# Earlier squaring, scaling and splitting of the first two second-layer expert weights, between the query pass and the output pass

A Trainium2 kernel in raw Bass, reviewed for correctness before it was run.

## The reference

~~~python
import numpy as np
import jax
import jax.numpy as jnp
def _softmax(x, axis=-1):
    return jax.nn.softmax(x, axis=axis)
def _gelu(x):
    return jax.nn.gelu(x, approximate=True)
def _silu(x):
    return jax.nn.silu(x)
def _sigmoid(x):
    return jax.nn.sigmoid(x)
def _layernorm(x, axis=-1, eps=1e-05):
    m = jnp.mean(x, axis=axis, keepdims=True)
    v = jnp.var(x, axis=axis, keepdims=True)
    return (x - m) / jnp.sqrt(v + eps)
def _scatter_add(tgt, idx, src, axis=0):
    return tgt.at[idx].add(src)
def _segment_sum(src, seg, n):
    return jax.ops.segment_sum(src, seg, n)
kernel_name = 'mk_xattn_ffn_d1_seqx_r4_397407'
def setup_inputs(seed: int=0):
    np.random.seed(seed)
    _w = jnp.asarray
    def _rec_inputs():
        import jax
        import jax.numpy as jnp
        _rk = jax.random.key(seed)
        x = -0.0003929 + 0.9999 * jax.random.normal(jax.random.fold_in(_rk, 1), (4, 512, 256), jnp.float32)
        _lenS = 512 - jax.random.randint(jax.random.fold_in(_rk, 7), (4,), 0, max(1, 512 // 4) + 1, jnp.int32)
        _lenS2 = 512 - jax.random.randint(jax.random.fold_in(_rk, 8), (4,), 0, max(1, 512 // 4) + 1, jnp.int32)
        _ctx_1024P = jax.random.normal(jax.random.fold_in(_rk, 11), (4, 16, 256), jnp.float32)
        _ctx_1024c = jax.random.dirichlet(jax.random.fold_in(_rk, 511), 0.3 * jnp.ones((16,), jnp.float32), (4, 512))
        _ctx_1024t = jnp.einsum('bsk,bkd->bsd', _ctx_1024c, _ctx_1024P)
        _ctx_1024t = _ctx_1024t * jax.lax.rsqrt(jnp.mean(jnp.square(_ctx_1024t)) + 1e-12) * 0.953939
        ctx_1024 = 2.81802e-05 + 1.00001 * (_ctx_1024t + 0.3 * jax.random.normal(jax.random.fold_in(_rk, 611), (4, 512, 256), jnp.float32))
        _validS = jnp.arange(512)[None, :] < _lenS[:, None]
        _validS2 = jnp.arange(512)[None, :] < _lenS2[:, None]
        _causal = jnp.tril(jnp.ones((512, 512), dtype=bool))
        mask_BxS2_ff1 = jnp.where(jnp.ones((4, 512), dtype=bool), 1.0, 0.0).astype(jnp.float32)
        return (x, ctx_1024, mask_BxS2_ff1)
    x, ctx_1024, mask_BxS2_ff1 = _rec_inputs()
    def _L0_xattn_setup():
        import jax, jax.numpy as jnp
        import numpy as np
        D_MODEL = 256
        HEADS = 16
        DEPTH = D_MODEL // HEADS
        B, S = (4, 1024)
        EPS_K = 1e-06
        EPS_LN = 1e-06
        def _layernorm(x, g, b):
            m = jnp.mean(x, axis=-1, keepdims=True)
            var = jnp.var(x, axis=-1, keepdims=True)
            return (x - m) * jax.lax.rsqrt(var + EPS_LN) * g + b
        def _split_heads(x):
            bsz, sl, _ = x.shape
            return x.reshape(bsz, sl, HEADS, DEPTH).transpose(0, 2, 1, 3)
        key = jax.random.key(seed)
        ks = jax.random.split(key, 8)
        lecun = 1.0 / np.sqrt(D_MODEL)
        glorot = np.sqrt(2.0 / (D_MODEL + D_MODEL))
        return {'q': jax.random.normal(ks[0], (B, S, D_MODEL), jnp.float32), 'k': jax.random.normal(ks[1], (B, S, D_MODEL), jnp.float32), 'v': jax.random.normal(ks[2], (B, S, D_MODEL), jnp.float32), 'mask': jnp.ones((B, S), jnp.float32), 'wq': jax.random.normal(ks[3], (D_MODEL, D_MODEL), jnp.float32) * lecun, 'wk': jax.random.normal(ks[4], (D_MODEL, D_MODEL), jnp.float32) * lecun, 'wv': jax.random.normal(ks[5], (D_MODEL, D_MODEL), jnp.float32) * lecun, 'ln_gamma': jnp.ones((D_MODEL,), jnp.float32), 'ln_beta': jnp.zeros((D_MODEL,), jnp.float32), 'dense_w': jax.random.normal(ks[6], (D_MODEL, D_MODEL), jnp.float32) * glorot, 'dense_b': jnp.zeros((D_MODEL,), jnp.float32)}
    _L0_xattn_all = _L0_xattn_setup()
    _L0_xattn_in = {k: v for k, v in _L0_xattn_all.items() if k in ('wq', 'wk', 'wv', 'ln_gamma', 'ln_beta', 'dense_w', 'dense_b')}
    del _L0_xattn_all
    def _L0_ffn_setup():
        import jax, jax.numpy as jnp
        import numpy as np
        D_MODEL = 256
        NUM_EXPERTS = 8
        TOP_K = 2
        key = jax.random.key(seed)
        k_x, k_g, k_w1, k_w2 = jax.random.split(key, 4)
        B, S, D, E = (4, 512, D_MODEL, NUM_EXPERTS)
        s_in = 1.0 / np.sqrt(D)
        s_hid = 1.0 / np.sqrt(4 * D)
        return {'x': jax.random.normal(k_x, (B, S, D), dtype=jnp.float32), 'gate_w': jax.random.uniform(k_g, (E, D), jnp.float32, -s_in, s_in), 'w1': jax.random.uniform(k_w1, (E, 4 * D, D), jnp.float32, -s_in, s_in), 'w2': jax.random.uniform(k_w2, (E, D, 4 * D), jnp.float32, -s_hid, s_hid)}
    _L0_ffn_all = _L0_ffn_setup()
    _L0_ffn_in = {k: v for k, v in _L0_ffn_all.items() if k in ('gate_w', 'w1', 'w2')}
    del _L0_ffn_all
    return {'x': x, 'ctx_1024': ctx_1024, 'mask_BxS2_ff1': mask_BxS2_ff1, 'L0_xattn_wq': _L0_xattn_in['wq'], 'L0_xattn_wk': _L0_xattn_in['wk'], 'L0_xattn_wv': _L0_xattn_in['wv'], 'L0_xattn_ln_gamma': _L0_xattn_in['ln_gamma'], 'L0_xattn_ln_beta': _L0_xattn_in['ln_beta'], 'L0_xattn_dense_w': _L0_xattn_in['dense_w'], 'L0_xattn_dense_b': _L0_xattn_in['dense_b'], 'L0_ffn_gate_w': _L0_ffn_in['gate_w'], 'L0_ffn_w1': _L0_ffn_in['w1'], 'L0_ffn_w2': _L0_ffn_in['w2']}
def reference(x, ctx_1024, mask_BxS2_ff1, L0_xattn_wq, L0_xattn_wk, L0_xattn_wv, L0_xattn_ln_gamma, L0_xattn_ln_beta, L0_xattn_dense_w, L0_xattn_dense_b, L0_ffn_gate_w, L0_ffn_w1, L0_ffn_w2):
    import jax
    import jax.numpy as jnp
    def _L0_xattn_ref(q, k, v, mask, wq, wk, wv, ln_gamma, ln_beta, dense_w, dense_b):
        import jax, jax.numpy as jnp
        import numpy as np
        D_MODEL = 256
        HEADS = 16
        DEPTH = D_MODEL // HEADS
        B, S = (4, 1024)
        EPS_K = 1e-06
        EPS_LN = 1e-06
        def _layernorm(x, g, b):
            m = jnp.mean(x, axis=-1, keepdims=True)
            var = jnp.var(x, axis=-1, keepdims=True)
            return (x - m) * jax.lax.rsqrt(var + EPS_LN) * g + b
        def _split_heads(x):
            bsz, sl, _ = x.shape
            return x.reshape(bsz, sl, HEADS, DEPTH).transpose(0, 2, 1, 3)
        bsz = q.shape[0]
        em = mask[:, None, :, None]
        qh = _split_heads(_layernorm(q @ wq, ln_gamma, ln_beta))
        kh = _split_heads(_layernorm(k @ wk, ln_gamma, ln_beta))
        vh = _split_heads(_layernorm(v @ wv, ln_gamma, ln_beta))
        q_prime = jax.nn.relu(qh) + EPS_K
        k_prime = (jax.nn.relu(kh) + EPS_K) * em
        vh = vh * em
        kv = jnp.einsum('bhnd,bhne->bhde', k_prime, vh)
        z = 1.0 / (jnp.einsum('bhnd,bhd->bhn', q_prime, k_prime.sum(axis=-2)) + EPS_K)
        att = jnp.einsum('bhnd,bhde,bhn->bhne', q_prime, kv, z)
        att = att.reshape(bsz, -1, D_MODEL)
        out = att @ dense_w + dense_b
        return _layernorm(out, ln_gamma, ln_beta)
    def _L0_ffn_ref(x, gate_w, w1, w2):
        import jax, jax.numpy as jnp
        import numpy as np
        D_MODEL = 256
        NUM_EXPERTS = 8
        TOP_K = 2
        gate_logits = jnp.einsum('bsd,ed->bse', x, gate_w)
        top_v, top_i = jax.lax.top_k(gate_logits, TOP_K)
        gates = jax.nn.softmax(top_v, axis=-1)
        combine = jnp.sum(jax.nn.one_hot(top_i, NUM_EXPERTS, dtype=x.dtype) * gates[..., None], axis=-2)
        out = jnp.zeros_like(x)
        for e in range(NUM_EXPERTS):
            h = jax.nn.relu(jnp.einsum('bsd,fd->bsf', x, w1[e]))
            y = jnp.einsum('bsf,df->bsd', h, w2[e])
            out = out + combine[..., e, None] * y
        return out
    x = x + _L0_xattn_ref(_layernorm(x, axis=-1), ctx_1024, ctx_1024, mask_BxS2_ff1, L0_xattn_wq, L0_xattn_wk, L0_xattn_wv, L0_xattn_ln_gamma, L0_xattn_ln_beta, L0_xattn_dense_w, L0_xattn_dense_b)
    x = x + _L0_ffn_ref(_layernorm(x, axis=-1), L0_ffn_gate_w, L0_ffn_w1, L0_ffn_w2)
    return x
_drawn_inputs = setup_inputs
def setup_inputs(seed=0):
    import zlib
    import numpy as np
    out = dict(_drawn_inputs(seed))
    spreads = {'L0_xattn_ln_gamma': (1.0, 0.2),
     'L0_xattn_ln_beta': (0.0, 0.1),
     'L0_xattn_dense_b': (0.0, 0.1)}
    factors = {}
    for name, (base, spread) in spreads.items():
        noise = np.random.default_rng([zlib.crc32(name.encode()), seed]).standard_normal(out[name].shape)
        drawn = base * np.exp(spread * noise) if base else spread * noise
        out[name] = jnp.asarray(drawn.astype(out[name].dtype))
    for name, factor in factors.items():
        out[name] = (out[name] * factor).astype(out[name].dtype)
    return out
~~~

## The kernel before

This version passed the check below.

Parts that the change does not touch are left out, as marked.

~~~python
from contextlib import ExitStack
import concourse.bass as bass
import numpy as np
from concourse import mybir
F32 = mybir.dt.float32
F16 = mybir.dt.float16
BF16 = mybir.dt.bfloat16
I32 = mybir.dt.int32
U32 = mybir.dt.uint32
ALU = mybir.AluOpType
ACT = mybir.ActivationFunctionType
AX = mybir.AxisListType
P = 128
B, S, D = 4, 512, 256
N = B * S
DC = D // P
H, DH = 16, 16
HPC = P // DH
E, F, TOPK = 8, 1024, 2
FC = F // P
NT = N // P
NH = S // H
NLT = P // NH
TPB = S // P
ST = N * TOPK // P + E - 1
UNIT = D * F // P
VA = P + 2
KVW = P + HPC
NORM1, NORM2 = 2.0 ** 11, 2.0 ** 15
GATE_UP = 2.0 ** 12
PAD = N
EPS_IN, EPS_LN, EPS_K = 1e-5, 1e-6, 1e-6
CONSTS = {}
# ... lines 34 to 39 left out
CW = _at
# ... lines 41 to 61 left out
def build(nc, xq, xr, ctxT, maskT, wq, wkv, wd, gamma, beta, gbT, bd, gw, w1, w2, consts, out):
    x2_rows = nc.dram_tensor("x2_rows", [N + P, 2 * D], F16).ap()
    with ExitStack() as stack:
        def sb(name, shape, dt=F32):
            return stack.enter_context(nc.sbuf_tensor(name, shape, dt))
        def sem(name):
            return stack.enter_context(nc.semaphore(name))
        bank = [stack.enter_context(nc.psum_tensor(f"bank{i}", [P, 512], F32)) for i in range(8)]
        w_sb = sb("w_sb", [P, 2 * E + 1, UNIT])
        wq_sb = sb("wq_sb", [P, DC, D])
        wkv_sb = sb("wkv_sb", [P, DC, 2 * D])
# ... lines 73 to 114 left out
        def place(k):
            return w_sb[:, k + 1:k + 3].rearrange("p a (t d) -> p (a t) d", d=D)
        xq_sb = place(E + 2)
        att_sb = place(E + 4)
# ... lines 119 to 133 left out
        def carve(*shape):
            size = int(np.prod(shape))
            a = carved[0]
            carved[0] += size
# ... lines 138 to 159 left out
        load = carve(TOPK * NT * 3 // 2).bitcast(F16).rearrange("p (k a) -> p k a", a=3)
        used = work[:, :, :, :].rearrange("p i a d -> p (i a d)").bitcast(F16)
        pairs = TOPK * NT * ST
        in_tile = used[:, 0:pairs].rearrange("p (k s) -> p k s", s=ST)
        carry = used[:, pairs:4 * pairs].rearrange("p (k a s) -> p k a s", a=3, s=ST)
        in_row = x_sb[:, 0:TOPK * NT * P // (2 * D), :].rearrange("p t d -> p (t d)").bitcast(F16).rearrange(
            "p (k r) -> p k r", r=P)
        exp_f = carve(ST)
        exp_i = carve(ST).bitcast(I32)
        slot_f = carve(ST)
        slot_row = carve(ST).bitcast(U32)
        slot_gate = carve(ST)
        slot_scale = carve(ST)
        def lent(a, n, dt=F16):
            return x_sb[:, a:a + 2 * n].rearrange("p (u n) d -> p u (n d)", u=2).bitcast(dt)
        hT_sb, xg_sb, gT_sb, y_sb = lent(0, 2), lent(8, 1), lent(10, 1), lent(12, 1, F32)
        hidden_sb = x_sb[:, 4:8, :].rearrange("p a b -> p (a b)")
        row_sb = sb("row_sb", [P, 2, 1], U32)
        grow_sb = sb("grow_sb", [P, 2, 1], U32)
        zero_sb = sb("zero_sb", [P, D])
        kv_ps, kvacc_ps = bank[0:4], bank[4:6]
        xT_ps, q_ps, qT_ps, att_ps = bank[6], (bank[7], bank[2]), bank[0], bank[1]
        aT_ps, o_ps, x2T_ps, lg_ps = bank[4], (bank[5], bank[1]), bank[2], bank[3]
        within_ps, total_ps, slots_ps = bank[6], bank[7], bank[0]
        h_ps, hT_ps, gT_ps, y_ps = bank[0:2], bank[2:4], bank[4][:, :].bitcast(F16), bank[5:7]
        total_sq = {(0, E): bank[3], (E, 2 * E - 2): bank[6], (2 * E - 2, 2 * E): bank[3]}
        consts_in, wkv_in, ctx_in, x_in = sem("consts_in"), sem("wkv_in"), [sem(f"ctx_in{i}") for i in range(4)], sem("x_in")
        small_in, late_in = sem("small_in"), sem("late_in")
        w1_in, w2_in = [sem(f"w1_in{i}") for i in range(2)], [sem(f"w2_in{i}") for i in range(E)]
        sq_done, sqsum_done, root_done, pow_done, clamp_done, inv_done, scale_done = (
            sem(n) for n in ("sq_done", "sqsum_done", "root_done", "pow_done", "clamp_done", "inv_done", "scale_done"))
        scaled_done = sem("scaled_done")
        whi_done, wlo_done, ident16_done = sem("whi_done"), sem("wlo_done"), sem("ident16_done")
        kv_done, kvstat_1, kvstat_2, kvmv_1, kvmv_2, kvstd_done, kvrs_done, kvnmr_done = (
            sem(n) for n in ("kv_done", "kvstat_1", "kvstat_2", "kvmv_1", "kvmv_2", "kvstd_done", "kvrs_done", "kvnmr_done"))
        kn_done, vn_done, kvgamma_done, kvbeta_done = (sem(n) for n in ("kn_done", "vn_done", "kvgamma_done", "kvbeta_done"))
        kp_done, va_done, vmask_done, acc_done, mask2_done = (sem(n) for n in ("kp_done", "va_done", "vmask_done", "acc_done", "mask2_done"))
        acc_copied = sem("acc_copied")
        kvbd_done, kvsum_done, kvg_done, vsc_done, vgb_done = (
            sem(n) for n in ("kvbd_done", "kvsum_done", "kvg_done", "vsc_done", "vgb_done"))
        xb_done = sem("xb_done")
        xq_in, xstat_done, xmv_done, xmvcopy_done, xstd_done, xrs_done = (
            sem(n) for n in ("xq_in", "xstat_done", "xmv_done", "xmvcopy_done", "xstd_done", "xrs_done"))
        spread_in = [sem(f"spread_in{i}") for i in range(B)]
        xn_done, xTps_done, xT_done, q_done, qn_done, relu_q = (
            sem(n) for n in ("xn_done", "xTps_done", "xT_done", "q_done", "qn_done", "relu_q"))
        qTps_done, qpT_done, attps_done, den_done, z_done, att_done = (
            sem(n) for n in ("qTps_done", "qpT_done", "attps_done", "den_done", "z_done", "att_done"))
        head_done = sem("head_done")
        aTps_done, aT_done, o_done, on_done, ogamma_done, og_done = (
            sem(n) for n in ("aTps_done", "aT_done", "o_done", "on_done", "ogamma_done", "og_done"))
# ... lines 211 to 231 left out
        hhi_done, hlo_done, yps_done, y_done, added, grow_first = (
            sem(n) for n in ("hhi_done", "hlo_done", "yps_done", "y_done", "added", "grow_first"))
        LAG2, LAG3 = 6, 8
        SMALL, LATE = 3, 5
        def wait(eng, s, count):
            if not isinstance(count, int) or count > 0:
                eng.wait_ge(s, count)
        def plain(eng, *needs):
# ... lines 240 to 242 left out
        def live(t, n):
            return not isinstance(t, int) or 0 <= t < n
        def col(t):
            return bass.DynSlice(t, 1)
        def behind(t, u, k):
            return t - k, (u - k) % TPB
        def batch_of(t, u):
            return t // TPB if isinstance(t, int) else (t - u) // TPB
        def unit(k):
            return w_sb[:, col(k + 1)].rearrange("p a n -> p (a n)")
        def split(k):
            both = w_sb[:, col(k)].rearrange("p a n -> p (a n)").bitcast(F16)
            return both[:, 0:UNIT], both[:, UNIT:2 * UNIT]
        HALF = UNIT // 2
        CONV2, CONV3 = 3, 9
        SQ3 = CONV3 - 2
        SPLIT = 2 * (2 * E - 2)
# ... lines 260 to 286 left out
        def _(sp):
# ... lines 288 to 317 left out
            for e in (0, 1):
                sp.dma_start(unit(E + e), w2[:, e]).then_inc(w2_in[e], 16)
            sp.wait_ge(bias_step, 5)
            for i in range(3):
                sp.dma_start(bias_rows[i:i + 1, :], bd_parts[:, i]).then_inc(bias_in, 16)
            for b in range(B):
                if b == B - 1:
                    sp.wait_ge(xTps_done, NT)
                    for e in (2, 3):
                        sp.dma_start(unit(E + e), w2[:, e]).then_inc(w2_in[e], 16)
                spread(b)
            for b in range(B):
                sp.wait_ge(spread_in[b], 16 * NLT)
            for e in (4, 5):
                sp.dma_start(unit(E + e), w2[:, e]).then_inc(w2_in[e], 16)
            def step(t, u):
                s, us = t - 4, u
# ... lines 335 to 338 left out
                if live(s, NT):
                    wait(sp, x2lo_done, s + 1)
                    sp.dma_start(x2_rows[bass.DynSlice(s * P, P), :], x2p_sb[:, us]).then_inc(x2_stored[us], 16)
                if isinstance(t, int) and t == NT + 1:
                    sp.wait_ge(head_done, NT)
                    for e in (6, 7):
                        sp.dma_start(unit(E + e), w2[:, e]).then_inc(w2_in[e], 16)
            pass23(sp, step, LAG3)
        @block.tensor
        def _(pe):
            def transpose(dst, src, chunks, done, eye=ident):
                for c in range(chunks):
                    last = nc.tensor.transpose(dst[:, c * P:(c + 1) * P], src[:, c * P:(c + 1) * P], eye)
                last.then_inc(done, 1)
            def add_squares(a, b):
                pe.wait_ge(sq_done, b + 1)
                nc.tensor.matmul(total_sq[a, b][:, 0:b - a], const("ones"), w_sq[:, a:b],
                                 start=True, stop=True).then_inc(sqsum_done, 1)
            pe.wait_ge(wkv_in, 16)
            def step1(t, u):
                if live(t, NT):
                    wait(pe, ctx_in[u], 16 * ((t - u) // TPB + 1) if isinstance(t, int) else (t - u) * (16 // TPB) + 16)
                    wait(pe, vn_done, t - (TPB - 1))
                    for c in range(DC):
# ... lines 363 to 379 left out
            def step2(t, u):
# ... lines 381 to 386 left out
                if live(s, NT):
                    if isinstance(s, int) and s == 1:
                        pe.wait_ge(vn_done, NT)
                    wait(pe, xT_done, s + 1)
                    wait(pe, qn_done, s - 1)
                    for c in range(DC):
                        last = nc.tensor.matmul(q_ps[us][:, 0:D], xT_sb[:, us, c * P:(c + 1) * P], wq_sb[:, c, :],
                                                start=(c == 0), stop=(c == DC - 1))
                    last.then_inc(q_done, 1)
                s, us = t - 5, (u - 5) % 2
                if live(s, NT):
                    b = s // TPB
                    wait(pe, kvbd_done, (b + 1) * DC)
                    wait(pe, kvsum_done, (b + 1) * DC)
                    wait(pe, qpT_done, s + 1)
                    wait(pe, att_done, s)
                    batch = kvbd[:, col(b)].rearrange("p a c n -> p (a c) n")
                    for c in range(DC):
                        last = nc.tensor.matmul(att_ps[:, c * KVW:(c + 1) * KVW], qpT_sb[:, us, c * P:(c + 1) * P],
                                                batch[:, c, :], start=True, stop=True)
                    last.then_inc(attps_done, 1)
                if live(t, NT):
                    wait(pe, xn_done, t + 1)
                    wait(pe, xT_done, t)
                    transpose(xT_ps, xn_sb[:, u], DC, xTps_done)
                if isinstance(t, int) and t == CONV2 - 1:
                    add_squares(0, E)
            pass23(pe, step2, LAG2)
            pe.wait_ge(kvbd_done, DC * B)
            pe.wait_ge(ones16_done, 1)
            pe.wait_ge(bias_in, 16 * 3)
            def step3(t, u):
                s, us = t - 6, u
                if live(s, NT):
                    wait(pe, x2_done, s + 1)
                    wait(pe, x2T_done, s)
                    transpose(x2T_ps, x2_sb[:, us], DC, x2Tps_done)
                if live(t, NT):
                    wait(pe, head_done, t + 1)
                    wait(pe, aT_done, t)
                    transpose(aT_ps, head_sb[:, u], DC, aTps_done)
                s, us = t - 7, (u - 7) % 2
                if live(s, NT):
                    wait(pe, x2T_done, s + 1)
                    wait(pe, topi_done, s)
                    for c in range(DC):
                        last = nc.tensor.matmul(lg_ps[:, 0:E], x2T_sb[:, us, c * P:(c + 1) * P], gw_sb[:, c, :],
                                                start=(c == 0), stop=(c == DC - 1))
                    last.then_inc(lgps_done, 1)
                s, us = t - 1, (u - 1) % 2
                if live(s, NT):
                    wait(pe, aT_done, s + 1)
                    wait(pe, on_done, s - 1)
                    for c in range(DC):
                        nc.tensor.matmul(o_ps[us][:, 0:D], aT_sb[:, us, c * P:(c + 1) * P], wd_sb[:, c, :],
                                         start=(c == 0), stop=False)
                    nc.tensor.matmul(o_ps[us][:, 0:D], ones16[:, :], bias_rows[:, :],
                                     start=False, stop=True).then_inc(o_done, 1)
                if isinstance(t, int) and t == CONV3 - 1:
                    add_squares(E, 2 * E - 2)
            pass23(pe, step3, LAG3)
            pe.wait_ge(chosen_done, 1)
            flat = chosen[:, :, :].rearrange("p t e -> p (t e)")
            nc.tensor.matmul(within_ps[:, 0:NT * E], const("tri"), flat, start=True, stop=True).then_inc(within_done, 1)
            nc.tensor.matmul(total_ps[:, 0:NT * E], const("ones"), flat, start=True, stop=True).then_inc(total_done, 1)
            add_squares(2 * E - 2, 2 * E)
            for k in range(TOPK * NT):
                if k % NT == 0:
                    pe.wait_ge(spread_done, k // NT + 1)
                last = nc.tensor.matmul(slots_ps[:, 0:3 * ST], in_row[:, k, :], carry[:, k].rearrange("p a s -> p (a s)"),
                                        start=(k == 0), stop=(k == TOPK * NT - 1))
            last.then_inc(slots_done, 1)
            pe.wait_ge(exp_done, 1)
            pe.wait_ge(slot_done, 1)
            pe.wait_ge(ident16_done, 1)
            pe.wait_ge(wlo_done, 2 * E)
            def rows_T(j, par):
                wait(pe, gathered[par], (j - par) * 8 + 16)
                wait(pe, gT_done, j)
                transpose(gT_ps, xg_sb[:, par], 2 * DC, gTps_done, ident16[:, :])
            def expert(j, layer):
                e = pe.value_load(exp_i[0:1, col(j)], min_val=0, max_val=E - 1)
                return split(layer * E + e)
            def products(dst, parts, first, last):
                (s_hi, s_lo), (m_hi, m_lo) = parts
# ... lines 472 to 506 left out
            layer1(0, 0)
            pe.wait_ge(wlo_done, SPLIT + 2)
            pass4(pe, step4)
        @block.scalar
        def _(act):
            def norm(dst, src, r, m, done):
                nc.scalar.activation(dst, src, ACT.Identity, bias=m, scale=r).then_inc(done, 1)
            def root(k, s, us, eps):
                wait(act, mv_done[k], s + 1)
                nc.scalar.activation(std[k][:, us], mv[k][:, us, 1:2], ACT.Sqrt, bias=const(eps)).then_inc(std_done[k], 1)
            def sum_squares(k, before, need, count, dst=squares):
                plain(act, (need, count), (sq_done, before))
                nc.scalar.activation(dst, unit(k), ACT.Square, accum_out=w_sq[:, col(k)]).then_inc(sq_done, 1)
            def roots(a, b, parts):
                act.wait_ge(sqsum_done, parts)
                nc.scalar.activation(w_root[:, a:b], total_sq[a, b][:, 0:b - a], ACT.Sqrt).then_inc(root_done, 1)
            def leading(k, half, count, scaled=False):
                a, b = half * HALF, (half + 1) * HALF
                if scaled:
                    plain(act, (scaled_done, (count + 1) // 2))
                    nc.scalar.copy(split(k)[0][:, a:b], unit(k)[:, a:b]).then_inc(whi_done, 1)
                else:
                    plain(act, (wlo_done, count - half))
                    nc.scalar.activation(split(k)[0][:, a:b], unit(k)[:, a:b], ACT.Copy,
                                         scale=w_scale[:, col(k)]).then_inc(whi_done, 1)
            act.wait_ge(consts_in, 16)
            def step1(t, u):
# ... lines 534 to 550 left out
                s, us = t - 3, (u - 3) % TPB
                if live(s, NT) and us == TPB - 1:
                    wait(act, acc_done, s + 1)
                    wait(act, kvbd_done, batch_of(s, us) * DC)
                    for c in range(DC):
                        nc.scalar.copy(kvacc_sb[:, c], kvacc_ps[c][:, 0:VA]).then_inc(acc_copied, 1)
                e, odd = (t - u) // 2 + u // 2, u // 2
                if u % 2 == 0 and live(e - 2, E - 1):
                    sum_squares(e - 2, (t - u - 2) // 2 + odd, w1_in[odd], (e - odd) * 16)
                if live(t, NT):
                    a, b = u % 2 * HALF, (u % 2 + 1) * HALF
                    act.dma_start(unit(e)[:, a:b], w1[:, col(e)].rearrange("p a n -> p (a n)")[:, a:b]).then_inc(w1_in[odd], 16)
            pass1(act, step1)
# ... lines 564 to 566 left out
            def step2(t, u):
                s, us = t - 1, (u - 1) % 2
                if live(s, NT):
                    wait(act, xTps_done, s + 1)
                    nc.scalar.copy(xT_sb[:, us], xT_ps[:, 0:D]).then_inc(xT_done, 1)
                s, us = t - 3, (u - 3) % 2
                if live(s, NT):
                    wait(act, nmr_done["q"], s + 1)
                    norm(qn_sb[:, us], q_ps[us][:, 0:D], rs["q"][:, us], nmr["q"][:, us], qn_done)
                s, us = t - 4, u
                if live(s, NT):
                    wait(act, qTps_done, s + 1)
                    wait(act, qpT_done, s - 1)
                    for c in range(DC):
                        nc.scalar.activation(qr_sb[:, us, c * P:(c + 1) * P], qT_ps[:, c * P:(c + 1) * P], ACT.Relu,
                                             bias=gbT_sb[:, 1, c:c + 1], scale=gbT_sb[:, 0, c:c + 1]).then_inc(relu_q, 1)
                s, us = t - 2, u
                if live(s, NT):
                    root("q", s, us, "eps_ln")
                if isinstance(t, int) and t == CONV2 - 1:
                    sum_squares(E - 1, E, w1_in[1], 16 * E, w_sb[:, 0])
                    roots(0, E, 1)
                if isinstance(t, int) and t == CONV2:
                    act.wait_ge(scale_done, 1)
                i, half = t - CONV2, (u - CONV2) % 2
                if live(i, 2 * E):
                    leading((i - half) // 2, half, i, scaled=half == 1)
            pass23(act, step2, LAG2)
            act.wait_ge(wlo_done, 2 * E)
            for e in range(4):
                sum_squares(E + e, E + e + 1, w2_in[e], 16, w_sb[:, E])
            def step3(t, u):
                s, us = t - 1, (u - 1) % 2
                if live(s, NT):
                    wait(act, aTps_done, s + 1)
                    nc.scalar.copy(aT_sb[:, us], aT_ps[:, 0:D]).then_inc(aT_done, 1)
                s, us = t - 3, (u - 3) % 2
                if live(s, NT):
                    wait(act, nmr_done["o"], s + 1)
                    norm(on_sb[:, us], o_ps[us][:, 0:D], rs["o"][:, us], nmr["o"][:, us], on_done)
                s, us = t - 6, u
                if live(s, NT):
                    wait(act, x2_done, s + 1)
                    wait(act, x2_stored[us], (s - us) * 8)
                    nc.scalar.copy(x2p_sb[:, us, 0:D], x2_sb[:, us]).then_inc(x2hi_done, 1)
                    wait(act, x2Tps_done, s + 1)
                    wait(act, lgps_done, s - 1)
                    nc.scalar.copy(x2T_sb[:, us], x2T_ps[:, 0:D]).then_inc(x2T_done, 1)
                s, us = t - 2, u
                if live(s, NT):
                    root("o", s, us, "eps_ln")
                s, us = t - 4, u
                if live(s, NT):
                    root("r", s, us, "eps_in")
                if isinstance(t, int) and SQ3 <= t < CONV3:
                    e = 4 + t - SQ3
                    sum_squares(E + e, E + e + 1, w2_in[e], 16)
                if isinstance(t, int) and t == CONV3 - 1:
                    roots(E, 2 * E - 2, 2)
                    act.wait_ge(scale_done, 2)
                i, half = t - CONV3, (u - CONV3) % 2
                if live(i, 2 * E - 4):
                    leading(E + (i - half) // 2, half, 2 * E + i)
            pass23(act, step3, LAG3)
            act.wait_ge(gdiff_done, 1)
            nc.scalar.activation(gdiff[:, 1], gdiff[:, 0], ACT.Exp).then_inc(gexp_done, 1)
            act.wait_ge(wlo_done, SPLIT)
            for e in (E - 2, E - 1):
                sum_squares(E + e, E + e + 1, w2_in[e], 16, w_sb[:, 2 * E - 2])
            roots(2 * E - 2, 2 * E, 3)
            act.wait_ge(scale_done, 3)
            for i, k in enumerate((2 * E - 2, 2 * E - 1)):
                nc.scalar.activation(unit(k), unit(k), ACT.Copy, scale=w_scale[:, k:k + 1]).then_inc(scaled_done, 1)
                act.wait_ge(scaled_done, E + i + 1)
                act.wait_ge(wlo_done, SPLIT + i)
                nc.scalar.copy(split(k)[0], unit(k)).then_inc(whi_done, 1)
            act.wait_ge(slots_done, 1)
            act.wait_ge(gate_done, 1)
            def step4(j, par):
                for half in range(2):
                    wait(act, hps_done, j * 2 + half + 1)
                    if live(j - 1, ST):
                        wait(act, hTps_done, (j - 1) * 2 + half + 1)
                    nc.scalar.activation(hidden_sb[:, half * 512:(half + 1) * 512], h_ps[half][:, :], ACT.Relu).then_inc(relu_done, 1)
                for half in range(2):
                    wait(act, hTps_done, j * 2 + half + 1)
                    if live(j - 1, ST):
                        wait(act, yps_done, j)
                    nc.scalar.copy(hT_sb[:, 0, half * 512:(half + 1) * 512], hT_ps[half][:, :]).then_inc(hhi_done, 1)
                if live(j - 1, ST):
                    gated(j - 1, 1 - par)
            def gated(j, par):
                wait(act, yps_done, j + 1)
                wait(act, added, (j - 1) * 16)
                nc.scalar.mul(y_sb[:, par], y_ps[par][:, 0:D], slot_gate[:, col(j)]).then_inc(y_done, 1)
            pass4(act, step4)
            gated(ST - 1, (ST - 1) % 2)
        @block.gpsimd
        def _(pool):
# ... lines 666 to 685 left out
            def step2(t, u):
# ... lines 687 to 689 left out
                i, half = t - CONV2 + 1, (u - CONV2 + 1) % 2
                if isinstance(i, int) and i == 0:
                    pool.wait_ge(scale_done, 1)
                if half == 0 and live(i, 2 * E):
                    raw = unit(i // 2)[:, HALF:]
                    nc.gpsimd.tensor_tensor(raw, raw, w_scale[:, col(i // 2)].to_broadcast([P, HALF]), ALU.mult).then_inc(scaled_done, 1)
                i, half = t - CONV2 - 1, (u - CONV2 - 1) % 2
                if half == 1 and live(i, 2 * E):
                    k = (i - half) // 2
                    plain(pool, (whi_done, i + 1))
                    hi, lo = split(k)
                    nc.gpsimd.tensor_tensor(lo[:, HALF:], unit(k)[:, HALF:], hi[:, HALF:], ALU.subtract).then_inc(wlo_done, 1)
            pass23(pool, step2, LAG2)
            for b in range(B):
                pool.wait_ge(spread_in[b], 16 * NLT)
# ... lines 705 to 718 left out
            for i, k in enumerate((2 * E - 2, 2 * E - 1)):
                pool.wait_ge(whi_done, SPLIT + i + 1)
                hi, lo = split(k)
                nc.gpsimd.tensor_tensor(lo, unit(k), hi, ALU.subtract).then_inc(wlo_done, 1)
            pool.wait_ge(slot_done, 1)
            for par in range(2):
# ... lines 725 to 752 left out
        def _(dve):
# ... lines 754 to 762 left out
            def shift(k, s, us):
                wait(dve, rs_done[k], s + 1)
                nc.vector.scalar_tensor_tensor(nmr[k][:, us], mv[k][:, us, 0:1], -1.0, rs[k][:, us],
                                               ALU.mult, ALU.mult).then_inc(nmr_done[k], 1)
            def scales(a, b, parts, norm):
                bits = w_root[:, a:b].bitcast(I32)
                dve.wait_ge(root_done, parts)
# ... lines 770 to 774 left out
                dve.wait_ge(inv_done, parts)
                nc.vector.tensor_scalar(w_scale[:, a:b], w_scale[:, a:b], norm / 2, None, ALU.mult).then_inc(scale_done, 1)
            def rest(k, a, b, count):
                wait(dve, whi_done, count + 1)
                hi, lo = split(k)
                nc.vector.scalar_tensor_tensor(lo[:, a:b], unit(k)[:, a:b], w_scale[:, col(k)], hi[:, a:b],
                                               ALU.mult, ALU.subtract).then_inc(wlo_done, 1)
            dve.wait_ge(consts_in, 16)
            nc.vector.tensor_copy(ident16[:, :], ident).then_inc(ident16_done, 1)
# ... lines 784 to 791 left out
            def step1(t, u):
# ... lines 793 to 832 left out
                s, us = q, uq
                if live(s, NT) and us == TPB - 1:
                    wait(dve, xmv_done, s + 1)
                    nc.vector.tensor_copy(x_mv[:, bass.DynSlice(s - us, TPB)].rearrange("p a d -> p (a d)"),
                                          x_mv1[:, :, :].rearrange("p a d -> p (a d)")).then_inc(xmvcopy_done, 1)
                s, us = t - 4, u
                if live(s, NT) and us == TPB - 1:
                    wait(dve, acc_copied, (batch_of(s, us) + 1) * DC)
                    if isinstance(s, int) and s < TPB:
                        dve.wait_ge(vgb_done, 2 * DC)
                    batch = kvbd[:, col(batch_of(s, us))].rearrange("p a c n -> p (a c) n")
# ... lines 844 to 854 left out
            def step2(t, u):
# ... lines 856 to 871 left out
                    wait(dve, den_done, s + 1)
                    nc.vector.reciprocal(z_sb[:, us], z_sb[:, us]).then_inc(z_done, 1)
                if live(t, NT):
                    wait(dve, xTps_done, t - 1)
                    nc.vector.tensor_scalar(xn_sb[:, u], xq_sb[:, col(t)].rearrange("p a d -> p (a d)"), x_mv[:, col(t), 0],
                                            x_rs[:, col(t)], ALU.subtract, ALU.mult).then_inc(xn_done, 1)
                if live(s, NT):
                    wait(dve, z_done, s + 1)
                    rows = att_sb[:, col(s)].rearrange("p a d -> p (a d)")
                    for c in range(DC):
                        last = nc.vector.tensor_tensor(
                            rows[:, c * P:(c + 1) * P].rearrange("p (h e) -> p h e", h=HPC),
                            both[:, c, 0:P].rearrange("p (h e) -> p h e", h=HPC),
                            z[:, c, :].unsqueeze(2).to_broadcast([P, HPC, DH]), ALU.mult)
                    last.then_inc(att_done, 1)
                s, us = t - 2, u
                if live(s, NT):
                    wait(dve, q_done, s + 1)
                    stats("q", s, us, q_ps[us][:, 0:D])
                if isinstance(t, int) and t == CONV2:
                    scales(0, E, 1, NORM1)
                i, half = t - CONV2 - 1, (u - CONV2 - 1) % 2
                if half == 0 and live(i, 2 * E):
                    rest((i - half) // 2, 0, HALF, i)
            pass23(dve, step2, LAG2)
            dve.wait_ge(xb_done, NT)
            def step3(t, u):
                s, us = t - 8, u
                if live(s, NT):
                    wait(dve, lgps_done, s + 1)
                    if us == 0:
                        wait(dve, choicev_done, s // 2)
                        wait(dve, choicei_done, s // 2)
                r, ur = t - 3, (u - 3) % 2
                s, us = t - 5, (u - 5) % 2
                if live(r, NT):
                    inverse("o", r, ur, None)
                if live(s, NT):
                    inverse("r", s, us, None)
                if live(r, NT):
                    shift("o", r, ur)
                if live(s, NT):
                    wait(dve, rs_done["r"], s + 1)
                    wait(dve, x2lo_done, s - 1)
                    wait(dve, x2Tps_done, s - 1)
                    nc.vector.tensor_scalar(x2_sb[:, us], x1_sb[:, us], mv["r"][:, us, 0:1], rs["r"][:, us],
                                            ALU.subtract, ALU.mult).then_inc(x2_done, 1)
                s, us = t - 8, u
                if live(s, NT):
                    plain(dve)
                    nc.vector.max(top_v[:, us], lg_ps[:, 0:E]).then_inc(topv_done, 1)
                s, us = t - 4, u
                if live(s, NT):
                    wait(dve, og_done, s + 1)
                    wait(dve, x1_stored[us], (s - us) * 8)
                    nc.vector.tensor_tensor(x1_sb[:, us], on_sb[:, us], x_sb[:, col(s)].rearrange("p a d -> p (a d)"),
                                            ALU.add).then_inc(x1_done, 1)
                s, us = t - 2, u
                if live(s, NT):
                    wait(dve, o_done, s + 1)
                    stats("o", s, us, o_ps[us][:, 0:D])
                s, us = t - 8, u
                if live(s, NT):
                    plain(dve, (topv_done, s + 1))
                    nc.vector.max_index(top_i[:, us], top_v[:, us], lg_ps[:, 0:E]).then_inc(topi_done, 1)
                s, us = t - 4, u
                if live(s, NT):
                    wait(dve, x1_done, s + 1)
                    stats("r", s, us, x1_sb[:, us])
                s, us = t - 8, u
                if live(s, NT) and us == 1:
                    pair = bass.DynSlice(s - 1, 2)
                    nc.vector.tensor_copy(choice_v[:, :, pair], top_v[:, :, 0:TOPK].rearrange("p t k -> p k t")).then_inc(choicev_done, 1)
                    wait(dve, topi_done, s + 1)
                    nc.vector.tensor_copy(choice_i[:, :, pair], top_i[:, :, 0:TOPK].rearrange("p t k -> p k t")).then_inc(choicei_done, 1)
                if isinstance(t, int) and t == CONV3 - 1:
                    scales(E, 2 * E - 2, 2, NORM2)
                i, half = t - CONV3 - 1, (u - CONV3 - 1) % 2
                if live(i, 2 * E - 4):
                    rest(E + (i - half) // 2, half * HALF, (half + 1) * HALF, 2 * E + i)
            pass23(dve, step3, LAG3)
            steps = [0]
            def chain(ins):
                steps[0] += 1
                ins.then_inc(slot_step, 1)
                dve.wait_ge(slot_step, steps[0])
            tt, ts = nc.vector.tensor_tensor, nc.vector.tensor_scalar
            dve.wait_ge(choicev_done, NT // 2)
            dve.wait_ge(choicei_done, NT // 2)
            experts = const("iota_e").unsqueeze(1)
            for k in range(TOPK):
                chain(tt(onehot[:, k], choice_i[:, k].unsqueeze(2).to_broadcast([P, NT, E]),
                         experts.to_broadcast([P, NT, E]), ALU.is_equal))
            tt(chosen[:, :, :], onehot[:, 0], onehot[:, 1], ALU.add).then_inc(chosen_done, 1)
            tt(gdiff[:, 0], choice_v[:, 1], choice_v[:, 0], ALU.subtract).then_inc(gdiff_done, 1)
            dve.wait_ge(total_done, 1)
            chain(nc.vector.tensor_copy(totT[:, :, :], total_ps[:, 0:NT * E].rearrange("p (t e) -> p e t", e=E)))
            chain(nc.vector.tensor_tensor_scan(incl[:, :, :].rearrange("p e t -> p (e t)"), const("restart"),
                                               totT[:, :, :].rearrange("p e t -> p (e t)"), 0.0, ALU.mult, ALU.add))
            chain(tt(tiles_cmp[:, :, :], incl[:, :, NT - 1:NT].to_broadcast([P, E, NT]),
                     const("fill").unsqueeze(1).to_broadcast([P, E, NT]), ALU.is_gt))
            chain(nc.vector.tensor_reduce(tiles_of[:, :], tiles_cmp[:, :, :], AX.X, ALU.add))
            chain(nc.vector.tensor_tensor_scan(ends[:, :], const("ones")[:, 0:E], tiles_of[:, :], 0.0, ALU.mult, ALU.add))
            chain(tt(starts[:, :], ends[:, :], tiles_of[:, :], ALU.subtract))
            chain(tt(base[:, :, :], incl[:, :, :], totT[:, :, :], ALU.subtract))
            chain(nc.vector.scalar_tensor_tensor(base[:, :, :], starts[:, :].unsqueeze(2).to_broadcast([P, E, NT]), float(P),
                                                 base[:, :, :], ALU.mult, ALU.add))
            dve.wait_ge(within_done, 1)
            chain(tt(pos[:, :, :], within_ps[:, 0:NT * E].rearrange("p (t e) -> p t e", e=E),
                     base[:, :, :].rearrange("p e t -> p t e"), ALU.add))
            for k in range(TOPK):
                chain(tt(picked[:, k * NT:(k + 1) * NT], onehot[:, k], pos[:, :, :], ALU.mult))
            chain(nc.vector.tensor_reduce(dest[:, :], picked[:, :, :], AX.X, ALU.add))
            chain(nc.vector.tensor_copy(dest_i[:, :], dest[:, :]))
            chain(ts(tile_i[:, :], dest_i[:, :], P.bit_length() - 1, None, ALU.logical_shift_right))
            chain(ts(row_i[:, :], dest_i[:, :], P - 1, None, ALU.bitwise_and))
            chain(nc.vector.tensor_copy(tile_f[:, :], tile_i[:, :]))
            chain(nc.vector.tensor_copy(row_f[:, :], row_i[:, :]))
            dve.wait_ge(gexp_done, 1)
            chain(ts(gdiff[:, 2], gdiff[:, 1], 1.0, None, ALU.add))
            chain(nc.vector.reciprocal(gate[:, 0], gdiff[:, 2]))
            chain(tt(gate[:, 1], gate[:, 0], gdiff[:, 1], ALU.mult))
            for k in range(TOPK):
                a, b = k * NT, (k + 1) * NT
                chain(ts(load[:, a:b, 0], const("token"), 1.0, None, ALU.add))
            chain(ts(gate_c[:, :], gate[:, :, :].rearrange("p k t -> p (k t)"), GATE_UP, None, ALU.mult))
            chain(nc.vector.tensor_copy(load[:, :, 1], gate_c[:, :]))
            chain(tt(load[:, :, 2], gate_c[:, :], load[:, :, 1], ALU.subtract))
            scales(2 * E - 2, 2 * E, 3, NORM2)
            for k in range(TOPK):
                a, b = k * NT, (k + 1) * NT
                chain(tt(in_row[:, a:b, :], row_f[:, a:b].unsqueeze(2).to_broadcast([P, NT, P]),
                         const("iota_p").unsqueeze(1).to_broadcast([P, NT, P]), ALU.is_equal))
                chain(tt(in_tile[:, a:b, :], tile_f[:, a:b].unsqueeze(2).to_broadcast([P, NT, ST]),
                         const("iota_st").unsqueeze(1).to_broadcast([P, NT, ST]), ALU.is_equal))
                tt(carry[:, a:b], in_tile[:, a:b, :].unsqueeze(2).to_broadcast([P, NT, 3, ST]),
                   load[:, a:b, :].unsqueeze(3).to_broadcast([P, NT, 3, ST]), ALU.mult).then_inc(spread_done, 1)
            chain(tt(exp_cmp[:, :, :], ends[:, :].unsqueeze(1).to_broadcast([P, ST, E]),
                     const("iota_st").unsqueeze(2).to_broadcast([P, ST, E]), ALU.is_le))
            chain(nc.vector.tensor_reduce(exp_f[:, :], exp_cmp[:, :, :], AX.X, ALU.add))
            chain(ts(exp_f[:, :], exp_f[:, :], float(E - 1), None, ALU.min))
            nc.vector.tensor_copy(exp_i[:, :], exp_f[:, :]).then_inc(exp_done, 1)
            dve.wait_ge(slots_done, 1)
            chain(ts(slot_f[:, :], slots_ps[:, 0:ST], 0.0, const("pad_row"), ALU.is_equal, ALU.mult))
            chain(nc.vector.scalar_tensor_tensor(slot_f[:, :], slots_ps[:, 0:ST], -1.0, slot_f[:, :], ALU.add, ALU.add))
            nc.vector.tensor_copy(slot_row[:, :], slot_f[:, :]).then_inc(slot_done, 1)
            chain(nc.vector.scalar_tensor_tensor(unscale[:, :], w_root[:, 0:E], 4.0 / (NORM1 * NORM2 * GATE_UP), w_root[:, E:2 * E],
                                                 ALU.mult, ALU.mult))
            chain(tt(exp_cmp[:, :, :], exp_f[:, :].unsqueeze(2).to_broadcast([P, ST, E]),
                     const("iota_e").unsqueeze(1).to_broadcast([P, ST, E]), ALU.is_equal))
            chain(tt(exp_cmp[:, :, :], exp_cmp[:, :, :], unscale[:, :].unsqueeze(1).to_broadcast([P, ST, E]), ALU.mult))
            chain(nc.vector.tensor_reduce(slot_scale[:, :], exp_cmp[:, :, :], AX.X, ALU.add))
            chain(nc.vector.tensor_copy(slot_gate[:, :], slots_ps[:, ST:2 * ST]))
            chain(tt(slot_gate[:, :], slot_gate[:, :], slots_ps[:, 2 * ST:3 * ST], ALU.add))
# ... lines 1026 to 1041 left out
def kernel(x, ctx_1024, mask_BxS2_ff1, L0_xattn_wq, L0_xattn_wk, L0_xattn_wv, L0_xattn_ln_gamma, L0_xattn_ln_beta,
# ... lines 1043 to 1067 left out
    args = [nc.dram_tensor(name, a.shape, F32, kind="ExternalInput").ap() for name, a in arrays.items()]
    out = nc.dram_tensor("out", [N + P, D], F32, kind="ExternalOutput").ap()
# ... lines 1070 to 1074 left out
~~~

## The change

The change moves the norm and the high/low fp16 split of the second-layer weights of experts 0 and 1 out of the third pass. Their sums of squares now run in the last two trips of the second pass, and their root, scale and split run between the two passes. The group of six weights that shared one norm step becomes a group of two and a group of four, so the third pass has eight half-splits to hide instead of twelve. Semaphore targets and the PSUM table of norm sums are renumbered to match.

~~~diff
--- before.py
+++ after.py
@@ -181,9 +181,9 @@
         xT_ps, q_ps, qT_ps, att_ps = bank[6], (bank[7], bank[2]), bank[0], bank[1]
         aT_ps, o_ps, x2T_ps, lg_ps = bank[4], (bank[5], bank[1]), bank[2], bank[3]
         within_ps, total_ps, slots_ps = bank[6], bank[7], bank[0]
         h_ps, hT_ps, gT_ps, y_ps = bank[0:2], bank[2:4], bank[4][:, :].bitcast(F16), bank[5:7]
-        total_sq = {(0, E): bank[3], (E, 2 * E - 2): bank[6], (2 * E - 2, 2 * E): bank[3]}
+        total_sq = {(0, E): bank[3], (E, E + 2): bank[3], (E + 2, 2 * E - 2): bank[6], (2 * E - 2, 2 * E): bank[3]}
         consts_in, wkv_in, ctx_in, x_in = sem("consts_in"), sem("wkv_in"), [sem(f"ctx_in{i}") for i in range(4)], sem("x_in")
         small_in, late_in = sem("small_in"), sem("late_in")
         w1_in, w2_in = [sem(f"w1_in{i}") for i in range(2)], [sem(f"w2_in{i}") for i in range(E)]
         sq_done, sqsum_done, root_done, pow_done, clamp_done, inv_done, scale_done = (
@@ -412,8 +412,9 @@
                 if isinstance(t, int) and t == CONV2 - 1:
                     add_squares(0, E)
             pass23(pe, step2, LAG2)
             pe.wait_ge(kvbd_done, DC * B)
+            add_squares(E, E + 2)
             pe.wait_ge(ones16_done, 1)
             pe.wait_ge(bias_in, 16 * 3)
             def step3(t, u):
                 s, us = t - 6, u
@@ -442,9 +443,9 @@
                                          start=(c == 0), stop=False)
                     nc.tensor.matmul(o_ps[us][:, 0:D], ones16[:, :], bias_rows[:, :],
                                      start=False, stop=True).then_inc(o_done, 1)
                 if isinstance(t, int) and t == CONV3 - 1:
-                    add_squares(E, 2 * E - 2)
+                    add_squares(E + 2, 2 * E - 2)
             pass23(pe, step3, LAG3)
             pe.wait_ge(chosen_done, 1)
             flat = chosen[:, :, :].rearrange("p t e -> p (t e)")
             nc.tensor.matmul(within_ps[:, 0:NT * E], const("tri"), flat, start=True, stop=True).then_inc(within_done, 1)
@@ -590,12 +591,19 @@
                     act.wait_ge(scale_done, 1)
                 i, half = t - CONV2, (u - CONV2) % 2
                 if live(i, 2 * E):
                     leading((i - half) // 2, half, i, scaled=half == 1)
+                if isinstance(t, int) and t >= NT + LAG2 - 2:
+                    act.wait_ge(wlo_done, 2 * E)
+                    e = t - (NT + LAG2 - 2)
+                    sum_squares(E + e, E + e + 1, w2_in[e], 16, w_sb[:, E])
             pass23(act, step2, LAG2)
-            act.wait_ge(wlo_done, 2 * E)
-            for e in range(4):
-                sum_squares(E + e, E + e + 1, w2_in[e], 16, w_sb[:, E])
+            roots(E, E + 2, 2)
+            act.wait_ge(scale_done, 2)
+            for i in range(4):
+                leading(E + i // 2, i % 2, 2 * E + i)
+            for e in (2, 3):
+                sum_squares(E + e, E + e + 1, w2_in[e], 16, w_sb[:, E + 1])
             def step3(t, u):
                 s, us = t - 1, (u - 1) % 2
                 if live(s, NT):
                     wait(act, aTps_done, s + 1)
@@ -621,21 +629,21 @@
                 if isinstance(t, int) and SQ3 <= t < CONV3:
                     e = 4 + t - SQ3
                     sum_squares(E + e, E + e + 1, w2_in[e], 16)
                 if isinstance(t, int) and t == CONV3 - 1:
-                    roots(E, 2 * E - 2, 2)
-                    act.wait_ge(scale_done, 2)
+                    roots(E + 2, 2 * E - 2, 3)
+                    act.wait_ge(scale_done, 3)
                 i, half = t - CONV3, (u - CONV3) % 2
-                if live(i, 2 * E - 4):
-                    leading(E + (i - half) // 2, half, 2 * E + i)
+                if live(i, 2 * E - 8):
+                    leading(E + 2 + (i - half) // 2, half, 2 * E + 4 + i)
             pass23(act, step3, LAG3)
             act.wait_ge(gdiff_done, 1)
             nc.scalar.activation(gdiff[:, 1], gdiff[:, 0], ACT.Exp).then_inc(gexp_done, 1)
             act.wait_ge(wlo_done, SPLIT)
             for e in (E - 2, E - 1):
                 sum_squares(E + e, E + e + 1, w2_in[e], 16, w_sb[:, 2 * E - 2])
-            roots(2 * E - 2, 2 * E, 3)
-            act.wait_ge(scale_done, 3)
+            roots(2 * E - 2, 2 * E, 4)
+            act.wait_ge(scale_done, 4)
             for i, k in enumerate((2 * E - 2, 2 * E - 1)):
                 nc.scalar.activation(unit(k), unit(k), ACT.Copy, scale=w_scale[:, k:k + 1]).then_inc(scaled_done, 1)
                 act.wait_ge(scaled_done, E + i + 1)
                 act.wait_ge(wlo_done, SPLIT + i)
@@ -893,8 +901,11 @@
                 i, half = t - CONV2 - 1, (u - CONV2 - 1) % 2
                 if half == 0 and live(i, 2 * E):
                     rest((i - half) // 2, 0, HALF, i)
             pass23(dve, step2, LAG2)
+            scales(E, E + 2, 2, NORM2)
+            for i in range(4):
+                rest(E + i // 2, i % 2 * HALF, (i % 2 + 1) * HALF, 2 * E + i)
             dve.wait_ge(xb_done, NT)
             def step3(t, u):
                 s, us = t - 8, u
                 if live(s, NT):
@@ -944,12 +955,12 @@
                     nc.vector.tensor_copy(choice_v[:, :, pair], top_v[:, :, 0:TOPK].rearrange("p t k -> p k t")).then_inc(choicev_done, 1)
                     wait(dve, topi_done, s + 1)
                     nc.vector.tensor_copy(choice_i[:, :, pair], top_i[:, :, 0:TOPK].rearrange("p t k -> p k t")).then_inc(choicei_done, 1)
                 if isinstance(t, int) and t == CONV3 - 1:
-                    scales(E, 2 * E - 2, 2, NORM2)
+                    scales(E + 2, 2 * E - 2, 3, NORM2)
                 i, half = t - CONV3 - 1, (u - CONV3 - 1) % 2
-                if live(i, 2 * E - 4):
-                    rest(E + (i - half) // 2, half * HALF, (half + 1) * HALF, 2 * E + i)
+                if live(i, 2 * E - 8):
+                    rest(E + 2 + (i - half) // 2, half * HALF, (half + 1) * HALF, 2 * E + 4 + i)
             pass23(dve, step3, LAG3)
             steps = [0]
             def chain(ins):
                 steps[0] += 1
@@ -996,9 +1007,9 @@
                 chain(ts(load[:, a:b, 0], const("token"), 1.0, None, ALU.add))
             chain(ts(gate_c[:, :], gate[:, :, :].rearrange("p k t -> p (k t)"), GATE_UP, None, ALU.mult))
             chain(nc.vector.tensor_copy(load[:, :, 1], gate_c[:, :]))
             chain(tt(load[:, :, 2], gate_c[:, :], load[:, :, 1], ALU.subtract))
-            scales(2 * E - 2, 2 * E, 3, NORM2)
+            scales(2 * E - 2, 2 * E, 4, NORM2)
             for k in range(TOPK):
                 a, b = k * NT, (k + 1) * NT
                 chain(tt(in_row[:, a:b, :], row_f[:, a:b].unsqueeze(2).to_broadcast([P, NT, P]),
                          const("iota_p").unsqueeze(1).to_broadcast([P, NT, P]), ALU.is_equal))
~~~

## The check

The check is the build for the chip, then a run in the instruction-level simulator with its race detector on. The run must end, and the outputs must be finite and agree with the reference within bounds. The ways it can end:

A. it passes
B. a data race: two accesses to the same memory (SBUF, PSUM or DRAM) that nothing orders, a PSUM bank conflict among them
C. a semaphore race: a wait that different increments can meet, or an increment or clear that is not ordered with a wait and can change what the wait sees
D. deadlock or hang: instructions wait on each other for ever, whether the build finds the cycle, the simulator stops, or the run times out
E. NaN or inf turns up in an output or on the way
F. wrong values: finite, but they differ from the reference by more than the check allows
G. a read of memory that was never written or still holds another tile's data, or an access out of bounds
H. the build refuses the kernel: no space, an operand or instruction that the hardware rules do not allow, or a check of the builder such as low-precision accumulation
I. the chip stops the program with an error

## The review, before the run

**Layout of the weight slots.** With E = 8, `unit(k)` is `w_sb[:, k + 1]`, the raw weights. `split(k)` is `w_sb[:, k]`, the fp16 hi and lo parts. Splitting unit k therefore overwrites the slot of raw unit k-1. Once units 0..k-1 are split, the only dead slot is k, which holds raw unit k-1.

**Scratch output of the squares (least trusted).** `sum_squares` writes a full [P, UNIT] fp32 result into `dst`, so a `w_sb` slot given as `dst` must be a dead slot.
- Units 8 and 9 use `w_sb[:, E]`, slot 8, behind `act.wait_ge(wlo_done, 2 * E)`. Units 0..7 are split by then, so slot 8 is dead. Safe.
- The tail squares of units 14 and 15 use slot 2E-2 = 14 behind `wlo_done >= SPLIT` = 28. Units 0..13 are split. Safe.
- The new line `sum_squares(E + e, E + e + 1, w2_in[e], 16, w_sb[:, E + 1])` for units 10 and 11 runs after units 8 and 9 are split. The dead slot is then E + 2 = 10. Slot 9 is `split(9)`, the hi/lo pair just being produced.

**Ordering at that line.** ACT issues `leading(9, 0)` and `leading(9, 1)`, each waiting for `wlo_done >= 18`, then the squares of unit 10. Those squares wait for `w2_in[2] >= 16` and `sq_done >= 11`, and for no `wlo_done` count. Both can hold while DVE is still on unit 9. `sq_done` reached 11 with unit 9's squares, and the DMA was released by `xTps_done`.

DVE's `rest(9, 0)` and `rest(9, 1)` wait for `whi_done` 19 and 20. They read `hi` and write `lo`, both in slot 9, and raise `wlo_done` to 19 and 20. ACT waits for neither before writing slot 9. The 20th `whi_done` releases `rest(9, 1)` just as ACT is free to start its 2048-element square, so the two should overlap in time as well. This is an unordered write against DVE's reads and writes.

Even with a wait on `wlo_done >= 20`, the squares would replace expert 1's second-layer hi and lo parts. Nothing rewrites slot 9 before `split(layer * E + e)` feeds the expert matmuls. Wrong values, perhaps NaN bit patterns in fp16, would follow, but the race comes first.

**Counts.** `sq_done` is one above the number of squared units. `add_squares(8, 10)` waits 11, (10, 14) waits 15 and (14, 16) waits 17. `sqsum_done`, `root_done` and `scale_done` each step 1, 2, 3, 4, matching the arguments of `roots` and `scales`. `wlo_done` reaches 16 + 4 + 8 = 28 = SPLIT.

**Loop bounds.** `live` is always true for a symbolic trip. In pass 3 the leading index is t - 9 and the rest index is t - 10. With the epilogue from t = 16 as integers, symbolic trips stay below 8. The new condition covers t = 20 and 21, giving e = 0 and 1, if pass 2 has NT + LAG2 = 22 trips. `pass23` itself is not shown.

**Deadlock.** The last pass-2 splits are issued at t = 18 on DVE and at t = 19 on Pool, before ACT's wait at t = 20. Between the passes the chain is ACT squares, PE `add_squares(E, E + 2)`, ACT root, DVE `scales`, ACT leading, DVE rest. No cycle.

**PSUM.** Bank 3 holds the (8, 10) sums. Its earlier (0, E) use was read by ACT long before. `lg_ps` first writes bank 3 behind `x2T_done`, which ACT raises after the root. Bank 6 for (10, 14) is free in pass 3. All `total_sq` keys exist.

**Other ordering.** `leading` on units 8 and 9 runs behind `scale_done >= 2`. Slot 8's scratch writes are complete through `sq_done` and `sqsum_done`. `leading(9)` overwrites raw unit 8 only after `wlo_done >= 18`. Dtypes and shapes are unchanged.

Chances: A 3%, B 85%, C 1%, D 2%, E 1%, F 6%, G 1%, H 1%, I 0%.

Forecast: B

## The result

The version failed with a data race.

~~~text
RaceCondition: Single-core race (core 0)
WRITE(w_sb) without proper synchronization with prior op WRITE(w_sb) which is Activation instruction #184, but this WRITE is only synchronized with Activation instructions through #183.
Prior Instruction I-2938 : ACT Activation wait:S[wlo_done]>=18 out=[dt.float16@w_sb_set+36864:[[69632, 128], [1, 1024]]] in=[dt.float32@w_sb_set+20480:[[34816, 128], [1, 1024]], 0, dt.float32@w_scale_set+9:[[16, 128], [1, 1]], 0] func=ActivationFunctionType.Copy  update:S[whi_done]++1
Current Instruction I-2945 : ACT Activation wait:S[sq_done]>=11 out=[dt.float32@w_sb_set+18432:[[34816, 128], [1, 2048]], dt.float32@w_sq_set+10:[[16, 128], [1, 1]]] in=[dt.float32@w_sb_set+22528:[[34816, 128], [1, 2048]], 0, 1, 0] func=ActivationFunctionType.Square  update:S[sq_done]++1
~~~

## The repair

A later version passed the same check. Against the failing version:

~~~diff
--- before.py
+++ after.py
@@ -596,19 +596,19 @@
                     act.wait_ge(wlo_done, 2 * E)
                     e = t - (NT + LAG2 - 2)
                     sum_squares(E + e, E + e + 1, w2_in[e], 16, w_sb[:, E])
             pass23(act, step2, LAG2)
             roots(E, E + 2, 2)
             act.wait_ge(scale_done, 2)
             for i in range(4):
                 leading(E + i // 2, i % 2, 2 * E + i)
             for e in (2, 3):
-                sum_squares(E + e, E + e + 1, w2_in[e], 16, w_sb[:, E + 1])
+                sum_squares(E + e, E + e + 1, w2_in[e], 16)
             def step3(t, u):
                 s, us = t - 1, (u - 1) % 2
                 if live(s, NT):
                     wait(act, aTps_done, s + 1)
                     nc.scalar.copy(aT_sb[:, us], aT_ps[:, 0:D]).then_inc(aT_done, 1)
                 s, us = t - 3, (u - 3) % 2
                 if live(s, NT):
                     wait(act, nmr_done["o"], s + 1)
                     norm(on_sb[:, us], o_ps[us][:, 0:D], rs["o"][:, us], nmr["o"][:, us], on_done)
~~~

## Why

**The fault.** The changed block between pass 2 and pass 3 ends with

`sum_squares(E + e, E + e + 1, w2_in[e], 16, w_sb[:, E + 1])` for `e in (2, 3)`.

Its scratch output is slot E + 1 = 9 of `w_sb`. `unit(k)` is slot k + 1 and `split(k)` is slot k, so slot 9 holds the fp16 hi and lo parts of unit 9. The `leading` loop just above writes the hi parts, and DVE's `rest` loop writes the lo parts.

**Decoding the message.** One slot is 2048 fp32 or 4096 fp16 elements.
- I-2938 writes 1024 fp16 elements at 36864 = 9 × 4096. It reads fp32 at 20480 = 10 × 2048, which is `unit(9)`. This is `leading(9, 0, 18)`, and its wait is count - half = 18.
- I-2945 writes 2048 fp32 elements at 18432 = 9 × 2048, the whole of slot 9. It reads slot 11, which is `unit(10)`, and accumulates into `w_sq` column 10. This is the square for e = 2, and its wait is E + e + 1 = 11.

Both run on ACT, and the checker wants a semaphore even there. The square waits for `w2_in[2]` and for `sq_done >= 11`. Eleven is reached by the squares of units 0 to 9 and one earlier increment in lines left out (unit 0's square already waits for 1), all before `leading(8, 0)`, so it says nothing of `leading(9, ·)`.

The latest ACT work known complete comes from the wait `wlo_done >= 18`. DVE's `rest(8, 1)` raises that count only after `whi_done >= 18`, which `leading(8, 1)` raises. That makes `leading(8, 1)` #183 and `leading(9, 0)` #184, an inference from the code that agrees with the tool.

**More than a missing wait.** By the same lines the square is also unordered with DVE's `rest(9, ·)`, which reads hi and writes lo in slot 9. A wait for `wlo_done >= 20` should order these pairs. The squares would then still replace expert 1's second-layer parts, which nothing shown rewrites before `expert` reads `split(layer * E + e)`. That variant was not run.

**Origin of the index.** Slot E was a dead slot once units 0 to 7 were split. After units 8 and 9 are split, the corresponding dead slot is E + 2, and only from `wlo_done >= 20`.

**The repair.** One line changes: the fifth argument is dropped, so the square writes the default `squares`. No write to slot 9 remains after its split, so the conflict is cured and the data is kept. Successive uses of `squares` are ordered by `sq_done`: unit 11 waits for 12, and unit 12 in pass 3 waits for 13.

`sum_squares(E + e, E + e + 1, ...)` passes `before` = E + e + 1, so unit k waits for k + 1 in general: unit 11 for 12 and unit 12 for 13. Each count is reached when the preceding unit's square has finished. The repaired version passed. All other changed lines, including the renumbered norms, the PSUM table and the earlier squares into `w_sb[:, E]`, stand in it untouched; the moved `leading` and `rest` loops are the other parties to the conflict and needed no change.

**Not settled.** The definition of `squares` is left out, so that it is free at this point rests on the passing run. No run shows whether the checker would also have reported the DVE pairs, or what values the failing version would have produced.

## On a chip

Harm is to be expected, though nothing was run on a chip. The Trainium skill's PSUM page says the ScalarE queue is strict FIFO, so the later square should replace the hi parts of expert 1's second layer, and its overview page calls unsynchronised access from two engines a real hazard, which covers DVE's `rest(9, ·)`. That the data is lost even with perfect ordering rests on the code, which in the lines shown does not rewrite slot 9 before the expert matmuls.

## The review in hindsight

The review found the faulty line and the right letter. The step that decided it was the slot map: "The dead slot is then E + 2 = 10. Slot 9 is `split(9)`, the hi/lo pair just being produced." It also saw that a further wait would leave wrong values.

It has one real gap. It set the square only against DVE: "This is an unordered write against DVE's reads and writes." The pair the tool reported is ACT against ACT, `leading(9, 0)` and the square of unit 10. The review listed both in issue order but never asked which semaphore orders the two writes. The square's needs, `(need, count), (sq_done, before)`, contain no `whi_done` or `wlo_done` count, and ACT's last such wait before it, `wlo_done >= 18`, does not reach `leading(9, 0)`, so nothing covers the earlier write. Its remark that the square and `rest(9, 1)` "should overlap in time as well" is not supported by any run and was not needed.

## What to carry to other kernels

When a buffer is recycled in place with shifted slots, recompute which slot is dead at every place where a scratch output moves; an index that was right before some units were converted may name live data afterwards. Check a scratch write against all accesses to that slot, including earlier instructions of the same engine, because the message above shows that program order between two ScalarE writes did not satisfy this race checker. Before adding a wait to settle such a race, ask whether the overwritten data is still needed: if it is, a wait that lets the scratch write follow it does not save it, and the destination or the place of the scratch write has to change.
